# Pool-engine filler writes to pace the indirect row gathers

A Trainium2 kernel in raw Bass, reviewed for correctness before it was run.

## The reference

~~~python
import numpy as np
import jax
import jax.numpy as jnp
def _softmax(x, axis=-1):
    return jax.nn.softmax(x, axis=axis)
def _gelu(x):
    return jax.nn.gelu(x, approximate=True)
def _silu(x):
    return jax.nn.silu(x)
def _sigmoid(x):
    return jax.nn.sigmoid(x)
def _layernorm(x, axis=-1, eps=1e-05):
    m = jnp.mean(x, axis=axis, keepdims=True)
    v = jnp.var(x, axis=axis, keepdims=True)
    return (x - m) / jnp.sqrt(v + eps)
def _scatter_add(tgt, idx, src, axis=0):
    return tgt.at[idx].add(src)
def _segment_sum(src, seg, n):
    return jax.ops.segment_sum(src, seg, n)
kernel_name = 'mk_dlrm_tower_d1_rec_r8_ea8353'
def setup_inputs(seed: int=0):
    np.random.seed(seed)
    _w = jnp.asarray
    def _rec_inputs():
        import jax
        import jax.numpy as jnp
        _tk = jax.random.key(seed)
        ids = jnp.stack([jax.random.randint(jax.random.fold_in(_tk, 200 + f), (2048,), 0, v, jnp.int32) for f, v in enumerate([1000, 1250, 1250, 1250, 1250, 1000, 1250, 1000, 1250, 125000, 12500, 1000, 1250, 1000, 1000, 1000, 12500, 1250, 1000, 12500, 1250, 12500, 1250, 1000, 12500, 1000])], axis=1)
        tbl_0 = 0.05 * jax.random.normal(jax.random.fold_in(_tk, 500 + 0), (1000, 128), jnp.float32)
        tbl_1 = 0.05 * jax.random.normal(jax.random.fold_in(_tk, 500 + 1), (1250, 128), jnp.float32)
        tbl_2 = 0.05 * jax.random.normal(jax.random.fold_in(_tk, 500 + 2), (1250, 128), jnp.float32)
        tbl_3 = 0.05 * jax.random.normal(jax.random.fold_in(_tk, 500 + 3), (1250, 128), jnp.float32)
        tbl_4 = 0.05 * jax.random.normal(jax.random.fold_in(_tk, 500 + 4), (1250, 128), jnp.float32)
        tbl_5 = 0.05 * jax.random.normal(jax.random.fold_in(_tk, 500 + 5), (1000, 128), jnp.float32)
        tbl_6 = 0.05 * jax.random.normal(jax.random.fold_in(_tk, 500 + 6), (1250, 128), jnp.float32)
        tbl_7 = 0.05 * jax.random.normal(jax.random.fold_in(_tk, 500 + 7), (1000, 128), jnp.float32)
        tbl_8 = 0.05 * jax.random.normal(jax.random.fold_in(_tk, 500 + 8), (1250, 128), jnp.float32)
        tbl_9 = 0.05 * jax.random.normal(jax.random.fold_in(_tk, 500 + 9), (125000, 128), jnp.float32)
        tbl_10 = 0.05 * jax.random.normal(jax.random.fold_in(_tk, 500 + 10), (12500, 128), jnp.float32)
        tbl_11 = 0.05 * jax.random.normal(jax.random.fold_in(_tk, 500 + 11), (1000, 128), jnp.float32)
        tbl_12 = 0.05 * jax.random.normal(jax.random.fold_in(_tk, 500 + 12), (1250, 128), jnp.float32)
        tbl_13 = 0.05 * jax.random.normal(jax.random.fold_in(_tk, 500 + 13), (1000, 128), jnp.float32)
        tbl_14 = 0.05 * jax.random.normal(jax.random.fold_in(_tk, 500 + 14), (1000, 128), jnp.float32)
        tbl_15 = 0.05 * jax.random.normal(jax.random.fold_in(_tk, 500 + 15), (1000, 128), jnp.float32)
        tbl_16 = 0.05 * jax.random.normal(jax.random.fold_in(_tk, 500 + 16), (12500, 128), jnp.float32)
        tbl_17 = 0.05 * jax.random.normal(jax.random.fold_in(_tk, 500 + 17), (1250, 128), jnp.float32)
        tbl_18 = 0.05 * jax.random.normal(jax.random.fold_in(_tk, 500 + 18), (1000, 128), jnp.float32)
        tbl_19 = 0.05 * jax.random.normal(jax.random.fold_in(_tk, 500 + 19), (12500, 128), jnp.float32)
        tbl_20 = 0.05 * jax.random.normal(jax.random.fold_in(_tk, 500 + 20), (1250, 128), jnp.float32)
        tbl_21 = 0.05 * jax.random.normal(jax.random.fold_in(_tk, 500 + 21), (12500, 128), jnp.float32)
        tbl_22 = 0.05 * jax.random.normal(jax.random.fold_in(_tk, 500 + 22), (1250, 128), jnp.float32)
        tbl_23 = 0.05 * jax.random.normal(jax.random.fold_in(_tk, 500 + 23), (1000, 128), jnp.float32)
        tbl_24 = 0.05 * jax.random.normal(jax.random.fold_in(_tk, 500 + 24), (12500, 128), jnp.float32)
        tbl_25 = 0.05 * jax.random.normal(jax.random.fold_in(_tk, 500 + 25), (1000, 128), jnp.float32)
        _rk = jax.random.fold_in(_tk, 7)
        r_bottom_output = -0.000520686 + 1.00062 * jax.random.normal(jax.random.fold_in(_rk, 101), (2048, 128), jnp.float32)
        W_top1 = 0.0456912 * jax.random.normal(jax.random.fold_in(_tk, 801), (479, 512), jnp.float32)
        W_top2 = 0.0441942 * jax.random.normal(jax.random.fold_in(_tk, 802), (512, 256), jnp.float32)
        W_top3 = 0.0625 * jax.random.normal(jax.random.fold_in(_tk, 803), (256, 1), jnp.float32)
        b_top1 = jnp.zeros((512,), jnp.float32)
        b_top2 = jnp.zeros((256,), jnp.float32)
        return (r_bottom_output, ids, tbl_0, tbl_1, tbl_2, tbl_3, tbl_4, tbl_5, tbl_6, tbl_7, tbl_8, tbl_9, tbl_10, tbl_11, tbl_12, tbl_13, tbl_14, tbl_15, tbl_16, tbl_17, tbl_18, tbl_19, tbl_20, tbl_21, tbl_22, tbl_23, tbl_24, tbl_25, W_top1, b_top1, W_top2, b_top2, W_top3)
    r_bottom_output, ids, tbl_0, tbl_1, tbl_2, tbl_3, tbl_4, tbl_5, tbl_6, tbl_7, tbl_8, tbl_9, tbl_10, tbl_11, tbl_12, tbl_13, tbl_14, tbl_15, tbl_16, tbl_17, tbl_18, tbl_19, tbl_20, tbl_21, tbl_22, tbl_23, tbl_24, tbl_25, W_top1, b_top1, W_top2, b_top2, W_top3 = _rec_inputs()
    def _L0_rec_setup():
        import jax, jax.numpy as jnp
        import numpy as np
        NUM_FEATURES = 27
        _TRIU_I, _TRIU_J = np.triu_indices(NUM_FEATURES, k=1)
        key = jax.random.key(seed)
        k1, k2 = jax.random.split(key)
        bottom_output = jax.random.normal(k1, (2048, 128), dtype=jnp.float32)
        embeddings = jax.random.normal(k2, (2048, 26, 128), dtype=jnp.float32)
        return {'bottom_output': bottom_output, 'embeddings': embeddings}
    _L0_rec_all = _L0_rec_setup()
    _L0_rec_in = {k: v for k, v in _L0_rec_all.items() if k in ()}
    del _L0_rec_all
    return {'r_bottom_output': r_bottom_output, 'ids': ids, 'tbl_0': tbl_0, 'tbl_1': tbl_1, 'tbl_2': tbl_2, 'tbl_3': tbl_3, 'tbl_4': tbl_4, 'tbl_5': tbl_5, 'tbl_6': tbl_6, 'tbl_7': tbl_7, 'tbl_8': tbl_8, 'tbl_9': tbl_9, 'tbl_10': tbl_10, 'tbl_11': tbl_11, 'tbl_12': tbl_12, 'tbl_13': tbl_13, 'tbl_14': tbl_14, 'tbl_15': tbl_15, 'tbl_16': tbl_16, 'tbl_17': tbl_17, 'tbl_18': tbl_18, 'tbl_19': tbl_19, 'tbl_20': tbl_20, 'tbl_21': tbl_21, 'tbl_22': tbl_22, 'tbl_23': tbl_23, 'tbl_24': tbl_24, 'tbl_25': tbl_25, 'W_top1': W_top1, 'b_top1': b_top1, 'W_top2': W_top2, 'b_top2': b_top2, 'W_top3': W_top3}
def reference(r_bottom_output, ids, tbl_0, tbl_1, tbl_2, tbl_3, tbl_4, tbl_5, tbl_6, tbl_7, tbl_8, tbl_9, tbl_10, tbl_11, tbl_12, tbl_13, tbl_14, tbl_15, tbl_16, tbl_17, tbl_18, tbl_19, tbl_20, tbl_21, tbl_22, tbl_23, tbl_24, tbl_25, W_top1, b_top1, W_top2, b_top2, W_top3):
    import jax
    import jax.numpy as jnp
    def _L0_rec_ref(bottom_output, embeddings):
        import jax, jax.numpy as jnp
        import numpy as np
        NUM_FEATURES = 27
        _TRIU_I, _TRIU_J = np.triu_indices(NUM_FEATURES, k=1)
        all_emb = jnp.concatenate([bottom_output[:, None, :], embeddings], axis=1)
        gram = jnp.einsum('bfd,bgd->bfg', all_emb, all_emb)
        return gram[:, _TRIU_I, _TRIU_J]
    e = jnp.stack([tbl_0[ids[:, 0]], tbl_1[ids[:, 1]], tbl_2[ids[:, 2]], tbl_3[ids[:, 3]], tbl_4[ids[:, 4]], tbl_5[ids[:, 5]], tbl_6[ids[:, 6]], tbl_7[ids[:, 7]], tbl_8[ids[:, 8]], tbl_9[ids[:, 9]], tbl_10[ids[:, 10]], tbl_11[ids[:, 11]], tbl_12[ids[:, 12]], tbl_13[ids[:, 13]], tbl_14[ids[:, 14]], tbl_15[ids[:, 15]], tbl_16[ids[:, 16]], tbl_17[ids[:, 17]], tbl_18[ids[:, 18]], tbl_19[ids[:, 19]], tbl_20[ids[:, 20]], tbl_21[ids[:, 21]], tbl_22[ids[:, 22]], tbl_23[ids[:, 23]], tbl_24[ids[:, 24]], tbl_25[ids[:, 25]]], axis=1)
    z = _L0_rec_ref(r_bottom_output, e)
    z = z.reshape(z.shape[0], -1)
    h = jnp.concatenate([z, r_bottom_output], axis=1)
    h = jnp.maximum(h @ W_top1 + b_top1, 0.0)
    h = jnp.maximum(h @ W_top2 + b_top2, 0.0)
    y = h @ W_top3
    return y
_drawn_inputs = setup_inputs
def setup_inputs(seed=0):
    import zlib
    import numpy as np
    out = dict(_drawn_inputs(seed))
    spreads = {'b_top1': (0.0, 0.1), 'b_top2': (0.0, 0.1)}
    factors = {}
    for name, (base, spread) in spreads.items():
        noise = np.random.default_rng([zlib.crc32(name.encode()), seed]).standard_normal(out[name].shape)
        drawn = base * np.exp(spread * noise) if base else spread * noise
        out[name] = jnp.asarray(drawn.astype(out[name].dtype))
    for name, factor in factors.items():
        out[name] = (out[name] * factor).astype(out[name].dtype)
    return out
~~~

## The kernel before

This version passed the check below.

~~~python
from contextlib import ExitStack
import numpy as np
import concourse.bass as bass
from concourse import mybir
F32 = mybir.dt.float32
F32R = mybir.dt.float32r
I32 = mybir.dt.int32
ALU = mybir.AluOpType
ACT = mybir.ActivationFunctionType
P = 128
BATCH = 2048
D = 128
NTAB = 26
NF = NTAB + 1
TILES = BATCH // P
TB = 2
BLOCKS = TILES // TB
NB = TB * P
S = 4
Q = P // S
QB = TB * Q
UQ = 8
UNITS = Q // UQ
HALF = UNITS // 2
NB2 = 2 * NB
TWO = 2 * NF
K = (NF - 1) // 2
FC = 9
PC = FC * K
NC = NF // FC
GW = NF + K
H1, H2 = 512, 256
V = 1000
VP = 125
VC = V // VP
SPLIT = 2
RAW_PARTS = slice(0, 112), slice(112, VP)
SIDE = 5
PICKED = [18, 0, 5, 7, 11, 13, 14, 15, 23, 25]
X = len(PICKED)
assert X == 2 * SIDE
TABLE_AT = [f for f in range(NTAB) if f not in PICKED] + PICKED
X0 = NF - X
R = X0
ORDER = [0] + [f + 1 for f in TABLE_AT]
def cut(start, sizes, end):
    out = []
    for n in sizes:
        out.append(range(start, start + n))
        start += n
    assert start == end
    return out
ROWS = [cut(0, [4, 4, 4, 4, 1], X0), cut(0, [4, 4, 4, 3, 2], X0)]
PRES = cut(0, [2, 2, 1], SIDE)
PRE = len(PRES)
HOT = 2
STEPS = [("rows", 0, 0), ("staged", 0), ("gram", 1, 0), ("gram", 1, 1), ("staged", 1), ("pick", 0), ("rows", 0, 1),
         ("pick", 1), ("rows", 0, 2), ("pick", 2), ("rows", 0, 3), ("pick", 3), ("rows", 0, 4), ("pick", 4),
         ("dense", 0), ("gram", 0, 0), ("rows", 1, 0), ("gram", 0, 1), ("dense", 1), ("rows", 1, 1),
         ("rows", 1, 2), ("dense", 2), ("rows", 1, 3), ("rows", 1, 4), ("dense", 3)]
FIRST_STEPS = [("rows", 0, 0), ("pre", 0), ("pre", 1), ("rows", 0, 1), ("pre", 2), ("staged", 0),
               ("staged", 1), ("rows", 0, 2), ("pick", 0), ("rows", 0, 3), ("pick", 1), ("pick", 2), ("pick", 3),
               ("rows", 0, 4), ("pick", 4), ("gram", 0, 0), ("rows", 1, 0), ("gram", 0, 1), ("rows", 1, 1),
               ("rows", 1, 2), ("rows", 1, 3), ("rows", 1, 4)]
HIGH_AT = {None: (0, 1), ("rows", 0, 0): (2,), ("pre", 0): (3,), ("pre", 1): (4, 5), ("rows", 0, 1): (6,),
           ("pre", 2): (7,), ("rows", 0, 2): (8,), ("pick", 0): (9,)}
LOW_AT = {("pre", 0): (0, 1), ("pre", 1): (2, 3), ("pre", 2): (4, 5), ("pick", 0): (6,),
          ("pick", 1): (7,), ("pick", 2): (8,), ("pick", 3): (9,), ("pick", 4): ()}
LAST_STEPS = STEPS[:STEPS.index(("dense", 1)) + 1] + [
    ("bottom", 0), ("rows", 1, 1), ("rows", 1, 2), ("dense", 2), ("rows", 1, 3), ("dense", 3), ("rows", 1, 4),
    ("dense", 0, 0)]
GROUP_KINDS = "pick", "rows", "pre"
GROUP_AT = {step: n for n, step in enumerate(s for s in STEPS if s[0] in GROUP_KINDS)}
GROUP_FIRST = {step: n for n, step in enumerate(s for s in FIRST_STEPS if s[0] in GROUP_KINDS)}
GROUPS = len(GROUP_AT)
RING = 3
assert GROUPS % RING == 0 and PRE % RING == 0 and len(GROUP_FIRST) == GROUPS + PRE
assert list(GROUP_AT) == [s for s in LAST_STEPS if s[0] in GROUP_KINDS]
LAST_ROWS = [("rows", t, len(ROWS[t]) - 1) for t in range(TB)]
assert all(GROUP_FIRST[s] == PRE + GROUP_AT[s] for s in LAST_ROWS + [("pick", SIDE - 2), ("pick", SIDE - 1)])
def group(b, step):
    if isinstance(b, int) and b == 0:
        return GROUP_FIRST[step]
    return PRE + GROUPS * b + GROUP_AT[step]
def slot(b, step):
    return (GROUP_FIRST if isinstance(b, int) and b == 0 else GROUP_AT)[step] % RING
def feat_end(b, t):
    return group(b, LAST_ROWS[t] if t else ("pick", SIDE - 1)) + 1
MLP = 7
STORES = 2 * S * 16
SIGNALS = {("rows", 0, 0): (0,), ("pick", 0): (0, 5, 10), ("rows", 0, 1): (0,), ("pick", 1): (2, 7, 12),
           ("rows", 0, 2): (1,), ("pick", 2): (2, 7, 12), ("rows", 0, 3): (0,), ("pick", 3): (2, 7, 12),
           ("pick", 4): (0, 5, 10, 14), ("dense", 0): (1, 3), ("rows", 1, 0): (0,), ("dense", 1): (0, 3, 6),
           ("rows", 1, 1): (0,), ("dense", 2): (0, 2, 5), ("rows", 1, 3): (0,), ("dense", 3): (0,)}
FIRST_SIGNALS = {**{("pre", p): tuple(n for a in range(len(PRES[p])) for n in (16 * a + 3, 16 * a + 11))
                    for p in range(PRE)},
                 **{("pick", g): (0, 4, 8, 12) for g in range(SIDE)}, **{("rows", 1, k): (0,) for k in range(len(ROWS[1]))}}
SIGNALS_BLOCK = sum(len(SIGNALS.get(step, ())) for step in STEPS)
SIGNALS_FIRST = sum(len(FIRST_SIGNALS.get(step, ())) for step in FIRST_STEPS)
FREE = 7
assert SIGNALS_BLOCK == TB * (X0 - 1) and set(STEPS[:STEPS.index(("pick", SIDE - 2)) + 1]) <= set(LAST_STEPS)
def signals_ahead(b, t, j):
    if b == 0:
        return (X0 - 1) * t + j - FREE
    if b == 1 and t == 0:
        return min(TB * (X0 - 1) - FREE + j, SIGNALS_FIRST)
    return SIGNALS_FIRST + SIGNALS_BLOCK * (b - 1) + (j if t else j - (X0 - 1))
RUNS = BLOCKS + 1
LAST_LOADS = {"sp": [(0, 0), (0, 1), (1, 0), (2, 0)], "pool": [(0, 3), (1, 3), (1, 2), (2, 3)],
              "act": [(0, 2), (1, 1), (2, 1), (2, 2)]}
assert sorted(sum(LAST_LOADS.values(), [])) == [(c, s) for c in range(NC) for s in range(S)]
def pair_rows():
    rows = []
    for f in range(NF):
        for k in range(1, K + 1):
            a, b = sorted((ORDER[f], ORDER[(f + k) % NF]))
            rows.append(a * NF - a * (a + 1) // 2 + b - a - 1)
    return rows
def wait(eng, sem, value):
    if isinstance(value, int) and value <= 0:
        return
    eng.wait_ge(sem, value)
def tower(nc, bottom, idx_rows, idx_cols, idx_pre, tables, w1p, w1b, b1, w2, b2, w3, consts, out):
    with ExitStack() as ctx:
        def sb(name, shape, dt=F32):
            return ctx.enter_context(nc.sbuf_tensor(name, shape, dt))
        def sem(name):
            return ctx.enter_context(nc.semaphore(name))
        const = sb("const", [P, P + VC])
        ident = const[:, 0:P]
        w1p_sb = sb("w1p_sb", [PC, NC, H1])
        w1b_sb = sb("w1b_sb", [P, H1])
        w2_sb = sb("w2_sb", [P, H1 // P, H2])
        w3_sb = sb("w3_sb", [P, H2 // P])
        b1_sb = sb("b1_sb", [P, H1 // P])
        b2_sb = sb("b2_sb", [P, H2 // P])
        parts = sb("parts", [VP, X, SPLIT, VC, D], F32R)
        work = sb("work", [P, 2 * VC * D])
        raw = work[0:VP, :].rearrange("p (n c d) -> p n c d", n=2, c=VC)
        idx = [sb(f"idx{t}", [P, R - 1], I32) for t in range(TB)]
        rows = [sb(f"rows{t}", [P, R, D]) for t in range(TB)]
        feat = [sb(f"feat{t}", [P, Q, S, NF]) for t in range(TB)]
        ids32 = sb("ids32", [P, (SIDE - 1) * NB2], I32)
        staged = sb("staged", [P, SIDE, TB, P])
        ids_pre = staged[:, :, :, :].rearrange("p f t n -> p (f t n)").bitcast(I32)
        onehot = [sb(f"onehot{h}", [VP, VC, NB2], F32R) for h in range(HOT)]
        gram = sb("gram", [P, TWO, QB])
        gram_last = gram[:, :, :].rearrange("p g q -> p (g q)").rearrange("p (t g q) -> p t g q", t=TB, g=TWO)
        pairs = sb("pairs", [PC, NC, S, QB])
        pairs_last = [rows[t][0:PC, 0:NC, :].rearrange("p c (s q) -> p c s q", s=S) for t in range(TB)]
        h1 = work[:, 0:H1 // P * NB].rearrange("p (c n) -> p c n", n=NB)
        h2 = work[:, H1 // P * NB:(H1 + H2) // P * NB].rearrange("p (c n) -> p c n", n=NB)
        rest = (H1 + H2) // P * NB
        botT = work[:, rest:rest + NB].rearrange("p (s t q) -> p s t q", s=S, t=TB)
        y = work[0:1, rest + NB:rest + 2 * NB]
        scratch = nc.dram_tensor("scratch", (BLOCKS - 1, S, NF + 1, GW, QB), F32, kind="Internal").ap()
        scratch_last = nc.dram_tensor("scratch_last", (TB, S, NF + 1, GW, Q), F32, kind="Internal").ap()
        turn_ps = ctx.enter_context(nc.psum_tensor("turn_ps", [P, RING, 4, P], F32))
        gram_ps = ctx.enter_context(nc.psum_tensor("gram_ps", [P, 2, 512], F32))
        rows_at = ctx.enter_context(nc.psum_tensor("rows_at", [P, VC], F32))
        mlp_ps = ctx.enter_context(nc.psum_tensor("mlp_ps", [P, 2, 2, NB], F32))
        const_in = sem("const_in")
        weights_in = sem("weights_in")
        raw_in = [sem(f"raw_in{n}") for n in range(2)]
        part_hi = sem("part_hi")
        part_lo = sem("part_lo")
        pad_zero = sem("pad_zero")
        rows_at_in = sem("rows_at_in")
        idx_in = [sem(f"idx_in{t}") for t in range(TB)]
        bottom_in = [sem(f"bottom_in{t}") for t in range(TB)]
        pre_in = sem("pre_in")
        ids_in = [sem(f"ids_in{h}") for h in range(2)]
        gathered = [[sem(f"gathered{t}_{k}") for k in range(len(ROWS[t]))] for t in range(TB)]
        step_done = sem("step_done")
        group_done = sem("group_done")
        group_out = sem("group_out")
        staged_out = sem("staged_out")
        onehot_done = sem("onehot_done")
        unit_done = sem("unit_done")
        unit_out = sem("unit_out")
        gram_stored = sem("gram_stored")
        pairs_in = [sem(f"pairs_in{c}") for c in range(NC)]
        last_pairs_in = [sem(f"last_pairs_in{c}") for c in range(NC)]
        last_pairs_by = {by: [sem(f"last_pairs_{by}{c}") for c in range(NC)] for by in LAST_LOADS}
        bot_done = sem("bot_done")
        mlp_done = sem("mlp_done")
        mlp_out = sem("mlp_out")
        y_stored = sem("y_stored")
        block = ctx.enter_context(nc.Block())
        def pair_rows_of(scratch_of, c, s):
            flat = scratch_of[s, :, :, :].rearrange("f g q -> (f g) q")
            at = FC * c * (GW + 1) + 1
            return flat[at:at + FC * (GW + 1), :].rearrange("(f g) n -> f g n", g=GW + 1)[:, 0:K, :]
        def hot(odd, g):
            return onehot[(PRE + SIDE * odd + g) % HOT]
        def load_last_pairs(eng, by):
            eng.wait_ge(gram_stored, STORES * RUNS)
            for c, s in LAST_LOADS[by]:
                eng.dma_start(pairs_last[TB - 1][:, c, s, :], pair_rows_of(scratch_last[TB - 1], c, s))\
                   .then_inc(last_pairs_by[by][c], 16)
        @block.sync
        def _(sp):
            def load_ids(b):
                if not isinstance(b, int) or b:
                    wait(sp, onehot_done, PRE + SIDE * b)
                cols = slice(0, (SIDE - 1) * NB2)
                sp.dma_start(ids32[:, cols], idx_cols[b][:, cols].to_broadcast((P, (SIDE - 1) * NB2)))                  .then_inc(ids_in[0], 16)
            def load_late_ids(b):
                sp.wait_ge(onehot_done, PRE + SIDE * b + 1)
                sp.dma_start(ids32[:, 0:NB2], idx_cols[b][:, (SIDE - 1) * NB2:].to_broadcast((P, NB2)))                  .then_inc(ids_in[1], 16)
            def load_tile(b, t):
                T = TB * b + t
                if not isinstance(b, int) or b:
                    wait(sp, group_done, group(b - 1, LAST_ROWS[t]) + 1)
                sp.dma_start(idx[t][:, :], idx_rows[T]).then_inc(idx_in[t], 16)
                sp.dma_start(rows[t][:, 0, :], bottom[T]).then_inc(bottom_in[t], 16)
            def store_gram(tiles, gram_of, scratch_of):
                sp.wait_ge(unit_out, UNITS * tiles)
                for s in range(S):
                    at = s % 2 * NF
                    own = slice(s // 2 * 64 + at, s // 2 * 64 + at + NF)
                    sp.dma_start(scratch_of[s, 0:NF, 0:NF, :], gram_of[own, at:at + NF, :]).then_inc(gram_stored, 16)
                    sp.dma_start(scratch_of[s, 0:NF, NF:GW, :], gram_of[own, at:at + K, :]).then_inc(gram_stored, 16)
            def load_pairs(stores, pairs_of, scratch_of, bottoms, loaded):
                sp.wait_ge(gram_stored, STORES * stores)
                wait(sp, bot_done, bottoms)
                for c in range(NC):
                    for s in range(S):
                        sp.dma_start(pairs_of(c, s), pair_rows_of(scratch_of, c, s)).then_inc(loaded[c], 16)
            def store_block(b):
                store_gram(TB * (b + 1), gram, scratch[b])
            def load_block(b):
                load_pairs(b + 1, lambda c, s: pairs[:, c, s, :], scratch[b], b + 1, pairs_in)
            def load_raw(n):
                wait(sp, part_lo, n - 1)
                rows_of = tables[PICKED[n]].rearrange("(p c) d -> p c d", p=VP)
                for part in RAW_PARTS:
                    sp.dma_start(raw[part, n % 2, :, :], rows_of[part, :, :]).then_inc(raw_in[n % 2], 16)
            load_tile(0, 0)
            sp.dma_start(const[:, :], consts).then_inc(const_in, 16)
            sp.dma_start(ids_pre[:, :], idx_pre.to_broadcast((P, SIDE * NB))).then_inc(pre_in, 16)
            load_raw(0)
            load_raw(1)
            load_tile(0, 1)
            load_ids(0)
            for n in range(2, X):
                load_raw(n)
            for dst, src in ((w1p_sb, w1p), (w1b_sb, w1b), (w2_sb, w2), (w3_sb, w3), (b1_sb, b1), (b2_sb, b2)):
                sp.dma_start(dst[:], src).then_inc(weights_in, 16)
            load_late_ids(0)
            load_ids(1)
            load_tile(1, 0)
            load_tile(1, 1)
            def block(b):
                store_block(b - 1)
                load_late_ids(b)
                load_block(b - 1)
                load_tile(b + 1, 0)
                load_ids(b + 1)
                load_tile(b + 1, 1)
            with sp.Fori(1, BLOCKS - 1) as i:
                block(i)
            store_block(BLOCKS - 2)
            load_late_ids(BLOCKS - 1)
            load_block(BLOCKS - 2)
            for t in range(TB):
                store_gram(TB * (BLOCKS - 1) + t + 1, gram_last[:, t, :, :], scratch_last[t])
                if t == 0:
                    load_pairs(BLOCKS, lambda c, s: pairs_last[0][:, c, s, :], scratch_last[0], 0, last_pairs_in)
            load_last_pairs(sp, "sp")
            sp.wait_ge(y_stored, 16 * RUNS)
        @block.gpsimd
        def _(pool):
            def gather_tile(b, t):
                pool.wait_ge(idx_in[t], 16 * (b + 1))
                if b:
                    pool.wait_ge(group_done, group(b - 1, LAST_ROWS[t]) + 1)
                for k, rows_of in enumerate(ROWS[t]):
                    for j in rows_of:
                        if j == 0:
                            continue
                        wait(pool, step_done, signals_ahead(b, t, j))
                        pool.indirect_dma_start(
                            rows[t][:, j, :], None, tables[TABLE_AT[j - 1]],
                            bass.IndirectOffsetOnAxis(ap=idx[t][:, j - 1:j], axis=0)).then_inc(gathered[t][k], 16)
            for b in range(BLOCKS):
                for t in range(TB):
                    gather_tile(b, t)
            load_last_pairs(pool, "pool")
        @block.tensor
        def _(pe):
            def group_slot(b, step):
                wait(pe, group_out, group(b, step) - RING + 1)
            def signal(b, step, n, instruction):
                if n in (FIRST_SIGNALS if isinstance(b, int) and b == 0 else SIGNALS).get(step, ()):
                    instruction.then_inc(step_done, 1)
                return instruction
            def turn_rows(b, t, k):
                step = "rows", t, k
                group_slot(b, step)
                if k == 0:
                    pe.wait_ge(bottom_in[t], 16 * (b + 1))
                pe.wait_ge(gathered[t][k], 16 * len([j for j in ROWS[t][k] if j]) * (b + 1))
                for a, j in enumerate(ROWS[t][k]):
                    last = signal(b, step, a, pe.transpose(turn_ps[:, slot(b, step), a, :], rows[t][:, j, :], ident))
                last.then_inc(group_done, 1)
            def pick(b, step, x, bank, moving, a=0):
                for c in range(VC):
                    for m in range(SPLIT):
                        last = signal(b, step, (VC * a + c) * SPLIT + m,
                                      pe.matmul(bank, parts[:, x, m, c, :], moving[:, c, :],
                                                start=(c == 0 and m == 0), stop=(c == VC - 1 and m == SPLIT - 1)))
                return last
            def pick_first(p):
                step = "pre", p
                group_slot(0, step)
                pe.wait_ge(onehot_done, p + 1)
                for a, x in enumerate(PRES[p]):
                    pe.wait_ge(part_lo, x + 1)
                    last = pick(0, step, x, turn_ps[:, slot(0, step), 2 * a:2 * a + 2, :],
                                onehot[p % HOT][:, :, a * NB:(a + 1) * NB], a)
                last.then_inc(group_done, 1)
            def pick_rows(b, odd, g, n):
                step = "pick", g
                x = g if odd else SIDE + g
                group_slot(b, step)
                pe.wait_ge(onehot_done, PRE + SIDE * b + g + 1)
                if isinstance(b, int) and b == 0:
                    pe.wait_ge(part_lo, x + 1)
                pick(b, step, x, turn_ps[:, slot(b, step), 0:n // P, :], hot(odd, g)[:, :, 0:n]).then_inc(group_done, 1)
            def gram_unit(b, t, u):
                T = TB * b + t
                if u == 0:
                    pe.wait_ge(group_out, feat_end(b, t))
                    pe.wait_ge(staged_out, TB * b + t + 1)
                wait(pe, unit_out, UNITS * T + u - 1)
                for r in range(UQ):
                    for h in range(2):
                        two = feat[t][:, u * UQ + r, 2 * h:2 * h + 2, :]
                        last = pe.matmul(gram_ps[h * 64:h * 64 + TWO, u % 2, r * TWO:(r + 1) * TWO], two, two,
                                         start=(r == 0), stop=True, skip_group_check=True)
                last.then_inc(unit_done, 1)
            def gram_half(b, t, half):
                for u in range(half * HALF, (half + 1) * HALF):
                    gram_unit(b, t, u)
            def dense(run, layer, t=None):
                n = NB if t is None else P
                if layer == 0:
                    pe.wait_ge(bot_done, run + 1)
                    if t is not None:
                        pe.wait_ge(mlp_out, MLP * run)
                    bot = botT[:, :, :, :].rearrange("d s t q -> d (s t q)") if t is None else botT[:, :, t, :]
                    for j in range(4):
                        last = pe.matmul(mlp_ps[:, j // 2, j % 2, 0:n], w1b_sb[:, j * P:(j + 1) * P], bot,
                                         start=(j % 2 == 0), stop=False, skip_group_check=True)
                        if t is None:
                            signal(None, ("dense", 0), j, last)
                elif layer == 1:
                    for c in range(NC):
                        if t is None:
                            pe.wait_ge(pairs_in[c], 16 * S * (run + 1))
                        elif t == 0:
                            pe.wait_ge(last_pairs_in[c], 16 * S)
                        else:
                            for by, loads in LAST_LOADS.items():
                                pe.wait_ge(last_pairs_by[by][c], 16 * len([1 for load in loads if load[0] == c]))
                        chunk = pairs[:, c, :, :] if t is None else pairs_last[t][:, c, :, :]
                        for j in range(4):
                            last = pe.matmul(mlp_ps[:, j // 2, j % 2, 0:n], w1p_sb[:, c, j * P:(j + 1) * P],
                                             chunk.rearrange("p s q -> p (s q)"),
                                             start=False, stop=(c == NC - 1), skip_group_check=True)
                            if c == NC - 1:
                                last.then_inc(mlp_done, 1)
                            elif t is None:
                                signal(None, ("dense", 1), 4 * c + j, last)
                elif layer == 2:
                    for j in range(2):
                        for c in range(4):
                            if j == 0:
                                pe.wait_ge(mlp_out, MLP * run + max(2, c + 1))
                            last = pe.matmul(mlp_ps[:, j, 0, 0:n], w2_sb[:, c, j * P:(j + 1) * P], h1[:, c, 0:n],
                                             start=(c == 0), stop=(c == 3))
                            if t is None and c < 3:
                                signal(None, ("dense", 2), 4 * j + c, last)
                        last.then_inc(mlp_done, 1)
                else:
                    for c in range(2):
                        pe.wait_ge(mlp_out, MLP * run + 5 + c)
                        last = pe.matmul(mlp_ps[0:1, 0, 0, 0:n], w3_sb[:, c:c + 1], h2[:, c, 0:n],
                                         start=(c == 0), stop=(c == 1))
                        if t is None and c == 0:
                            signal(None, ("dense", 3), c, last)
                    last.then_inc(mlp_done, 1)
            def block_steps(b, odd, steps, n=NB2):
                for kind, *step in steps:
                    if kind == "pick":
                        pick_rows(b, odd, *step, n)
                    elif kind == "pre":
                        pick_first(*step)
                    elif kind == "rows":
                        turn_rows(b, *step)
                    elif kind == "gram":
                        gram_half(b - step[0], *step)
                    elif kind == "dense":
                        dense(b - 1 if len(step) == 1 else b, *step)
            pe.wait_ge(const_in, 16)
            pe.wait_ge(pad_zero, 2)
            block_steps(0, 0, FIRST_STEPS)
            pe.wait_ge(weights_in, 16 * 6)
            with pe.Fori(1, BLOCKS // 2) as i:
                block_steps(2 * i - 1, 1, STEPS)
                block_steps(2 * i, 0, STEPS)
            block_steps(BLOCKS - 1, 1, LAST_STEPS, NB)
            for u in range(UNITS):
                gram_unit(BLOCKS - 1, 1, u)
            for layer in (1, 2, 3):
                dense(BLOCKS - 1, layer, 0)
            for layer in range(4):
                dense(RUNS - 1, layer, 1)
        @block.scalar
        def _(act):
            def staged_copy(b, odd, t):
                wait(act, unit_done, UNITS * (TB * (b - 1) + t + 1))
                wait(act, bot_done, b)
                if isinstance(b, int) and b == 0:
                    act.wait_ge(group_out, group(0, ("pre", PRE - 1)) + 1)
                else:
                    act.wait_ge(group_out, group(b - 1, ("pick", SIDE - 1)) + 1)
                at = X0 + (SIDE if odd else 0)
                act.activation(feat[t][:, :, :, at:at + SIDE].rearrange("d q s f -> d f s q"),
                               staged[:, :, t, :].rearrange("d f (s q) -> d f s q", s=S), ACT.Copy)\
                   .then_inc(staged_out, 1)
            def rows_copy(b, t, k):
                step, rows_of = ("rows", t, k), ROWS[t][k]
                act.wait_ge(group_done, group(b, step) + 1)
                wait(act, unit_done, UNITS * (TB * (b - 1) + t + 1))
                wait(act, bot_done, b)
                act.activation(feat[t][:, :, :, rows_of.start:rows_of.stop].rearrange("d q s f -> d f s q"),
                               turn_ps[:, slot(b, step), 0:len(rows_of), :].rearrange("d f (s q) -> d f s q", s=S),
                               ACT.Copy).then_inc(group_out, 1)
            def first_copy(p):
                step = "pre", p
                act.wait_ge(group_done, group(0, step) + 1)
                act.activation(staged[:, PRES[p].start:PRES[p].stop, :, :],
                               turn_ps[:, slot(0, step), 0:TB * len(PRES[p]), :]
                               .rearrange("d (f t) n -> d f t n", t=TB), ACT.Copy).then_inc(group_out, 1)
            def picks_copy(b, odd, g, n):
                step = "pick", g
                bank = turn_ps[:, slot(b, step), :, :]
                at = X0 + (g if odd else SIDE + g)
                act.wait_ge(group_done, group(b, step) + 1)
                act.wait_ge(staged_out, TB * (b + 1))
                for t in range(TB):
                    last = act.activation(feat[t][:, :, :, at].rearrange("d q s -> d s q"),
                                          bank[:, t, :].rearrange("d (s q) -> d s q", s=S), ACT.Copy)
                if n == NB2:
                    last = act.activation(staged[:, g, :, :], bank[:, TB:2 * TB, :], ACT.Copy)
                last.then_inc(group_out, 1)
            def bottom_copy(run, groups, tiles):
                act.wait_ge(group_out, groups)
                for t in tiles:
                    last = act.activation(botT[:, :, t, :], feat[t][:, :, :, 0].rearrange("d q s -> d s q"), ACT.Copy)
                last.then_inc(bot_done, 1)
            def dense_copy(run, layer, t=None):
                n = NB if t is None else P
                for j in {0: (), 1: range(4), 2: range(4, 6), 3: range(6, 7)}[layer]:
                    act.wait_ge(mlp_done, MLP * run + (j // 2 * 2 + 2 if layer == 1 else j + 1))
                    if layer == 1:
                        last = act.activation(h1[:, j, 0:n], mlp_ps[:, j // 2, j % 2, 0:n], ACT.Relu,
                                              bias=b1_sb[:, j:j + 1])
                    elif layer == 2:
                        last = act.activation(h2[:, j - 4, 0:n], mlp_ps[:, j - 4, 0, 0:n], ACT.Relu,
                                              bias=b2_sb[:, j - 4:j - 3])
                    elif t is None:
                        wait(act, y_stored, 16 * run)
                        last = act.activation(y.rearrange("p (t s q) -> p s t q", s=S, t=TB),
                                              mlp_ps[0:1, 0, 0, :].rearrange("p (s t q) -> p s t q", s=S, t=TB),
                                              ACT.Copy)
                    else:
                        act.wait_ge(y_stored, 16 * run)
                        last = act.activation(y[:, t * P:(t + 1) * P], mlp_ps[0:1, 0, 0, 0:P], ACT.Copy)
                    last.then_inc(mlp_out, 1)
                if layer == 3:
                    samples = slice(0, NB) if t is None else slice(t * P, (t + 1) * P)
                    act.wait_ge(mlp_out, MLP * (run + 1))
                    act.dma_start(out[:, run if t is None else BLOCKS - 1, samples], y[:, samples])\
                       .then_inc(y_stored, 16)
            def block_steps(b, odd, steps, n=NB2):
                for kind, *step in steps:
                    if kind == "rows":
                        rows_copy(b, *step)
                    elif kind == "pick":
                        picks_copy(b, odd, *step, n)
                    elif kind == "pre":
                        first_copy(*step)
                    elif kind == "staged":
                        staged_copy(b, odd, *step)
                    elif kind == "dense":
                        dense_copy(b - 1 if len(step) == 1 else b, *step)
                    elif kind == "bottom":
                        bottom_copy(b, feat_end(b, 0), step)
            def cut_high(n):
                act.wait_ge(raw_in[n % 2], 16 * len(RAW_PARTS) * (n // 2 + 1))
                act.activation(parts[:, n, 0, :, :], raw[:, n % 2, :, :], ACT.Copy).then_inc(part_hi, 1)
            for n in HIGH_AT[None]:
                cut_high(n)
            for step in FIRST_STEPS:
                block_steps(0, 0, [step])
                for n in HIGH_AT.get(step, ()):
                    cut_high(n)
            bottom_copy(0, PRE + GROUPS, range(TB))
            act.wait_ge(weights_in, 16 * 6)
            with act.Fori(1, BLOCKS // 2) as i:
                for odd in (1, 0):
                    b = 2 * i - odd
                    block_steps(b, odd, STEPS)
                    bottom_copy(b, PRE + GROUPS * (b + 1), range(TB))
            block_steps(BLOCKS - 1, 1, LAST_STEPS, NB)
            bottom_copy(RUNS - 1, PRE + GROUPS * BLOCKS, (1,))
            for layer in (1, 2, 3):
                dense_copy(BLOCKS - 1, layer, 0)
            load_last_pairs(act, "act")
            for layer in (1, 2, 3):
                dense_copy(RUNS - 1, layer, 1)
        @block.vector
        def _(dve):
            def compare(onehot_of, ids_of):
                n = onehot_of.shape[2]
                dve.tensor_tensor(onehot_of, ids_of.rearrange("p (o n) -> p o n", o=1).to_broadcast((VP, VC, n)),
                                  rows_at[0:VP, :].rearrange("p (c o) -> p c o", o=1).to_broadcast((VP, VC, n)),
                                  ALU.is_equal).then_inc(onehot_done, 1)
            def first_onehots(p):
                if p >= HOT:
                    dve.wait_ge(group_done, group(0, ("pre", p - HOT)) + 1)
                cols = slice(PRES[p].start * NB, PRES[p].stop * NB)
                compare(onehot[p % HOT][:, :, 0:cols.stop - cols.start], ids_pre[0:VP, cols])
            def onehots(b, odd, g, n):
                dve.wait_ge(ids_in[g // (SIDE - 1)], 16 * (b + 1))
                if g >= HOT:
                    dve.wait_ge(group_done, group(b, ("pick", g - HOT)) + 1)
                elif isinstance(b, int) and b == 0:
                    dve.wait_ge(group_done, group(0, ("pre", PRE + g - HOT)) + 1)
                else:
                    dve.wait_ge(group_done, group(b - 1, ("pick", SIDE + g - HOT)) + 1)
                compare(hot(odd, g)[:, :, 0:n], ids32[0:VP, g % (SIDE - 1) * NB2:g % (SIDE - 1) * NB2 + n])
            def gram_copy(T, t, gram_of):
                if t == 0:
                    wait(dve, gram_stored, STORES // 2 * T)
                for u in range(UNITS):
                    dve.wait_ge(unit_done, UNITS * T + u + 1)
                    dve.tensor_copy(gram_of[:, :, u * UQ:(u + 1) * UQ],
                                    gram_ps[:, u % 2, 0:UQ * TWO].rearrange("p (q g) -> p g q", g=TWO))                       .then_inc(unit_out, 1)
            def cut_low(n):
                dve.wait_ge(part_hi, n + 1)
                dve.tensor_tensor(parts[:, n, 1, :, :], raw[:, n % 2, :, :], parts[:, n, 0, :, :], ALU.subtract)\
                   .then_inc(part_lo, 1)
            def block_steps(b, odd, last_tile=gram[:, :, 0:Q], n=NB2):
                for g in range(HOT):
                    onehots(b, odd, g, n)
                gram_copy(2 * b - 1, 1, gram[:, :, Q:QB])
                for g in range(HOT, SIDE):
                    onehots(b, odd, g, n)
                gram_copy(2 * b, 0, last_tile)
            for u in range(2):
                dve.memset(gram_ps[:, u, :], 0.0).then_inc(pad_zero, 1)
            dve.wait_ge(const_in, 16)
            dve.tensor_copy(rows_at[:, :], const[:, P:P + VC]).then_inc(rows_at_in, 1)
            dve.wait_ge(rows_at_in, 1)
            dve.wait_ge(pre_in, 16)
            for (kind, step), lows in LOW_AT.items():
                if kind == "pre":
                    first_onehots(step)
                else:
                    onehots(0, 0, step, NB2)
                for n in lows:
                    cut_low(n)
            gram_copy(0, 0, gram[:, :, 0:Q])
            with dve.Fori(1, BLOCKS // 2) as i:
                block_steps(2 * i - 1, 1)
                block_steps(2 * i, 0)
            block_steps(BLOCKS - 1, 1, gram_last[:, 0, :, :], NB)
            gram_copy(TILES - 1, 1, gram_last[:, 1, :, :])
def kernel(**inputs):
    import concourse.bacc as bacc
    from concourse.bass_utils import run_bass_kernel_spmd
    nc = bacc.Bacc("TRN2", target_bir_lowering=False, num_devices=1)
    arrays = {}
    def given(name, a):
        a = np.ascontiguousarray(a)
        arrays[name] = a
        return nc.dram_tensor(name, a.shape, mybir.dt.from_np(a.dtype), kind="ExternalInput").ap()
    ids = np.asarray(inputs["ids"])
    w1 = np.asarray(inputs["W_top1"])
    npairs = NF * K
    bottom = given("bottom", np.asarray(inputs["r_bottom_output"]).reshape(TILES, P, D))
    idx_rows = given("idx_rows", ids[:, TABLE_AT[:R - 1]].reshape(TILES, P, R - 1))
    cols = ids[:, PICKED].reshape(BLOCKS, NB, X).transpose(0, 2, 1)
    two = np.stack([np.stack([cols[b, SIDE * (1 - b % 2):][:SIDE], cols[(b + 1) % BLOCKS, SIDE * (1 - b % 2):][:SIDE]], 1)
                    for b in range(BLOCKS)])
    idx_cols = given("idx_cols", two.reshape(BLOCKS, 1, SIDE * NB2))
    idx_pre = given("idx_pre", cols[0, 0:SIDE].reshape(1, SIDE * NB))
    tables = [given(f"tbl_{f}", inputs[f"tbl_{f}"]) for f in range(NTAB)]
    w1p = given("w1p", w1[pair_rows()].reshape(NC, PC, H1).transpose(1, 0, 2))
    w1b = given("w1b", w1[npairs:])
    b1 = given("b1", np.asarray(inputs["b_top1"]).reshape(H1 // P, P).T)
    w2 = given("w2", np.asarray(inputs["W_top2"]).reshape(H1 // P, P, H2).transpose(1, 0, 2))
    b2 = given("b2", np.asarray(inputs["b_top2"]).reshape(H2 // P, P).T)
    w3 = given("w3", np.asarray(inputs["W_top3"]).reshape(H2 // P, P).T)
    consts = np.zeros((P, P + VC), np.float32)
    consts[:, 0:P] = np.eye(P)
    consts[:, P:] = VC * np.arange(P)[:, None] + np.arange(VC)[None, :]
    consts = given("consts", consts)
    out = nc.dram_tensor("out", (1, BLOCKS, NB), F32, kind="ExternalOutput").ap()
    tower(nc, bottom, idx_rows, idx_cols, idx_pre, tables, w1p, w1b, b1, w2, b2, w3, consts, out)
    r = run_bass_kernel_spmd(nc, [arrays], core_ids=[0])
    return r.results[0]["out"].reshape(BATCH, 1)
~~~

## The change

The change spaces out the indirect gathers issued from the Pool queue, so that descriptor generation comes in a steadier stream instead of bursts. Before each gather, Pool fills a small scratch tile, `spacer`, with zeros. Nothing reads the tile, and its width, `SPACE`, sets the length of the gap. Each fill raises its own semaphore, `spaced`, and the gather's existing waits and increments stay as they were.

~~~diff
--- before.py
+++ after.py
@@ -105,8 +105,9 @@
     if b == 1 and t == 0:
         return min(TB * (X0 - 1) - FREE + j, SIGNALS_FIRST)
     return SIGNALS_FIRST + SIGNALS_BLOCK * (b - 1) + (j if t else j - (X0 - 1))
 RUNS = BLOCKS + 1
+SPACE = 128
 LAST_LOADS = {"sp": [(0, 0), (0, 1), (1, 0), (2, 0)], "pool": [(0, 3), (1, 3), (1, 2), (2, 3)],
               "act": [(0, 2), (1, 1), (2, 1), (2, 2)]}
 assert sorted(sum(LAST_LOADS.values(), [])) == [(c, s) for c in range(NC) for s in range(S)]
 def pair_rows():
@@ -126,8 +127,9 @@
             return ctx.enter_context(nc.sbuf_tensor(name, shape, dt))
         def sem(name):
             return ctx.enter_context(nc.semaphore(name))
         const = sb("const", [P, P + VC])
+        spacer = sb("spacer", [P, SPACE])
         ident = const[:, 0:P]
         w1p_sb = sb("w1p_sb", [PC, NC, H1])
         w1b_sb = sb("w1b_sb", [P, H1])
         w2_sb = sb("w2_sb", [P, H1 // P, H2])
@@ -171,8 +173,9 @@
         pre_in = sem("pre_in")
         ids_in = [sem(f"ids_in{h}") for h in range(2)]
         gathered = [[sem(f"gathered{t}_{k}") for k in range(len(ROWS[t]))] for t in range(TB)]
         step_done = sem("step_done")
+        spaced = sem("spaced")
         group_done = sem("group_done")
         group_out = sem("group_out")
         staged_out = sem("staged_out")
         onehot_done = sem("onehot_done")
@@ -279,8 +282,9 @@
                     for j in rows_of:
                         if j == 0:
                             continue
                         wait(pool, step_done, signals_ahead(b, t, j))
+                        pool.memset(spacer[:, :], 0.0).then_inc(spaced, 1)
                         pool.indirect_dma_start(
                             rows[t][:, j, :], None, tables[TABLE_AT[j - 1]],
                             bass.IndirectOffsetOnAxis(ap=idx[t][:, j - 1:j], axis=0)).then_inc(gathered[t][k], 16)
             for b in range(BLOCKS):
~~~

## The check

The check is the build for the chip, then a run in the instruction-level simulator with its race detector on. The run must end, and the outputs must be finite and agree with the reference within bounds. The ways it can end:

A. it passes
B. a data race: two accesses to the same memory (SBUF, PSUM or DRAM) that nothing orders, a PSUM bank conflict among them
C. a semaphore race: a wait that different increments can meet, or an increment or clear that is not ordered with a wait and can change what the wait sees
D. deadlock or hang: instructions wait on each other for ever, whether the build finds the cycle, the simulator stops, or the run times out
E. NaN or inf turns up in an output or on the way
F. wrong values: finite, but they differ from the reference by more than the check allows
G. a read of memory that was never written or still holds another tile's data, or an access out of bounds
H. the build refuses the kernel: no space, an operand or instruction that the hardware rules do not allow, or a check of the builder such as low-precision accumulation
I. the chip stops the program with an error

## The review, before the run

**What is new.** There is one SBUF tensor, one semaphore, and one Pool instruction before each gather: `pool.memset(spacer[:, :], 0.0).then_inc(spaced, 1)`.

**`spacer`, the doubtful place.** Pool is its only writer and nothing reads it. The same 512 bytes on all 128 partitions are written 8 blocks × 2 tiles × 16 gathers = 256 times. `spaced` is raised each time, but no `wait_ge(spaced, …)` exists on any engine, so the increment orders nothing.

The waits between two fills do not help either. `signals_ahead(0, 0, j)` returns j − 7, and `wait` drops values at or below zero. The first seven gathers, j = 1..7, therefore run as fill, DMA, fill, DMA with no semaphore wait between fills. Later `step_done` waits come from PE, and PE never waits on `spaced`. The DMA between two fills signals `gathered[t][k]`, which Pool does not wait on.

On silicon this overlap looks harmless. Each Q7 core serves its own 16 partitions of every instruction and starts the next after finishing its share. Two fills of the same shape thus land in order per core, and both write zero.

The check is about declared ordering, however. The Trainium skill's GPSIMD Engine Reference says that completion of a Pool instruction does not hold back the next one.

The passing kernel guards same-engine hazards explicitly:
- ACT waits `act.wait_ge(staged_out, TB * (b + 1))` before overwriting `staged`, which ACT itself read.
- ACT waits `wait(act, bot_done, b)` before rewriting feature column 0, which ACT's `bottom_copy` read.
- DVE waits `dve.wait_ge(rows_at_in, 1)` on its own copy.

No unguarded write-after-write on ACT, DVE or Pool was found in the earlier version. PE accumulation into one PSUM bank is the only repeated unguarded write, and it is naturally a special case. Whether the detector accepts program order for Pool write-after-write is the open question; the earlier code gives no precedent that it does.

**SBUF space.** Bytes per partition:
- `parts` 81920, `onehot` 32768, `feat` 27648, `rows` 17408, `gram` 13824
- `work` 8192, `ids32` 8192, `w1p_sb` 6144, `staged` 5120, `w2_sb` 4096, `pairs` 3072, `w1b_sb` 2048
- `const` 544, `idx` 128, small weights 32

The sum is 211136. With `spacer` it is 211648, against roughly 212992 usable. This is tight, but it fits with room for padding.

**Addresses.** Later tensors move by 512 bytes. All start at partition 0 and keep element alignment. No view depends on an absolute address.

**Operand rules.** A float32 memset of an SBUF tile is ordinary Pool work. It does not touch PSUM.

**Semaphores.** `spaced` reaches 256, while `gram_stored` already reaches 1152. Only Pool increments it and nobody waits, so no wait can be met by the wrong increment. The kernel holds well under the 256 semaphores on the core, of which some are reserved. Unconsumed increments already occur on `step_done`.

**Deadlock.** No wait was added. Pool issues the same gathers in the same order, and `gathered` counts are unchanged. A slower Pool only delays PE.

**Gather destinations.** `rows[t][:, j, :]` is still protected by `group_done` across blocks, and `idx_in` still precedes every index read. The tail's `pairs_last` view of `rows` is untouched.

**Values.** `spacer` feeds nothing. The float32r split, one-hot picks, Gram matrix and MLP are unchanged, and no new uninitialised read exists.

**Port contention.** Pool and DVE share an SBUF port pair. That affects time only.

**Least trust:** consecutive `pool.memset(spacer[:, :], 0.0)` instructions on one buffer with no wait on `spaced`.

A 41%, B 50%, C 2%, D 1%, E 0.5%, F 1%, G 0.5%, H 3%, I 1%

Forecast: B

## The result

The version failed with a data race.

~~~text
RaceCondition: Single-core race (core 0)
WRITE(spacer) without proper synchronization with prior op WRITE(spacer) which is Pool instruction #5, but this WRITE is only synchronized with Pool instructions through #4.
Prior Instruction I-342 :  PL Memset wait:S[idx_in0]>=16 out=[dt.float32@spacer_set:[[128, 128], [1, 128]]] mode=Const constant=0  update:S[spaced]++1
Current Instruction I-346 :  PL Memset out=[dt.float32@spacer_set:[[128, 128], [1, 128]]] mode=Const constant=0  update:S[spaced]++1
~~~

## The repair

A later version passed the same check. Against the failing version:

~~~diff
--- before.py
+++ after.py
@@ -79,11 +79,11 @@
 LAST_ROWS = [("rows", t, len(ROWS[t]) - 1) for t in range(TB)]
 assert all(GROUP_FIRST[s] == PRE + GROUP_AT[s] for s in LAST_ROWS + [("pick", SIDE - 2), ("pick", SIDE - 1)])
 def group(b, step):
-    if isinstance(b, int) and b == 0:
+    if b == 0:
         return GROUP_FIRST[step]
     return PRE + GROUPS * b + GROUP_AT[step]
 def slot(b, step):
-    return (GROUP_FIRST if isinstance(b, int) and b == 0 else GROUP_AT)[step] % RING
+    return (GROUP_FIRST if b == 0 else GROUP_AT)[step] % RING
 def feat_end(b, t):
     return group(b, LAST_ROWS[t] if t else ("pick", SIDE - 1)) + 1
 MLP = 7
@@ -118,7 +118,7 @@
             rows.append(a * NF - a * (a + 1) // 2 + b - a - 1)
     return rows
 def wait(eng, sem, value):
-    if isinstance(value, int) and value <= 0:
+    if value <= 0:
         return
     eng.wait_ge(sem, value)
 def tower(nc, bottom, idx_rows, idx_cols, idx_pre, tables, w1p, w1b, b1, w2, b2, w3, consts, out):
@@ -204,7 +204,7 @@
         @block.sync
         def _(sp):
             def load_ids(b):
-                if not isinstance(b, int) or b:
+                if b:
                     wait(sp, onehot_done, PRE + SIDE * b)
                 cols = slice(0, (SIDE - 1) * NB2)
                 sp.dma_start(ids32[:, cols], idx_cols[b][:, cols].to_broadcast((P, (SIDE - 1) * NB2)))                  .then_inc(ids_in[0], 16)
@@ -213,7 +213,7 @@
                 sp.dma_start(ids32[:, 0:NB2], idx_cols[b][:, (SIDE - 1) * NB2:].to_broadcast((P, NB2)))                  .then_inc(ids_in[1], 16)
             def load_tile(b, t):
                 T = TB * b + t
-                if not isinstance(b, int) or b:
+                if b:
                     wait(sp, group_done, group(b - 1, LAST_ROWS[t]) + 1)
                 sp.dma_start(idx[t][:, :], idx_rows[T]).then_inc(idx_in[t], 16)
                 sp.dma_start(rows[t][:, 0, :], bottom[T]).then_inc(bottom_in[t], 16)
@@ -261,8 +261,8 @@
                 load_tile(b + 1, 0)
                 load_ids(b + 1)
                 load_tile(b + 1, 1)
-            with sp.Fori(1, BLOCKS - 1) as i:
-                block(i)
+            for b in range(1, BLOCKS - 1):
+                block(b)
             store_block(BLOCKS - 2)
             load_late_ids(BLOCKS - 1)
             load_block(BLOCKS - 2)
@@ -283,6 +283,7 @@
                         if j == 0:
                             continue
                         wait(pool, step_done, signals_ahead(b, t, j))
+                        wait(pool, spaced, TB * (X0 - 1) * b + (X0 - 1) * t + j - 1)
                         pool.memset(spacer[:, :], 0.0).then_inc(spaced, 1)
                         pool.indirect_dma_start(
                             rows[t][:, j, :], None, tables[TABLE_AT[j - 1]],
@@ -296,7 +297,7 @@
             def group_slot(b, step):
                 wait(pe, group_out, group(b, step) - RING + 1)
             def signal(b, step, n, instruction):
-                if n in (FIRST_SIGNALS if isinstance(b, int) and b == 0 else SIGNALS).get(step, ()):
+                if n in (FIRST_SIGNALS if b == 0 else SIGNALS).get(step, ()):
                     instruction.then_inc(step_done, 1)
                 return instruction
             def turn_rows(b, t, k):
@@ -329,7 +330,7 @@
                 x = g if odd else SIDE + g
                 group_slot(b, step)
                 pe.wait_ge(onehot_done, PRE + SIDE * b + g + 1)
-                if isinstance(b, int) and b == 0:
+                if b == 0:
                     pe.wait_ge(part_lo, x + 1)
                 pick(b, step, x, turn_ps[:, slot(b, step), 0:n // P, :], hot(odd, g)[:, :, 0:n]).then_inc(group_done, 1)
             def gram_unit(b, t, u):
@@ -411,7 +412,7 @@
             pe.wait_ge(pad_zero, 2)
             block_steps(0, 0, FIRST_STEPS)
             pe.wait_ge(weights_in, 16 * 6)
-            with pe.Fori(1, BLOCKS // 2) as i:
+            for i in range(1, BLOCKS // 2):
                 block_steps(2 * i - 1, 1, STEPS)
                 block_steps(2 * i, 0, STEPS)
             block_steps(BLOCKS - 1, 1, LAST_STEPS, NB)
@@ -426,7 +427,7 @@
             def staged_copy(b, odd, t):
                 wait(act, unit_done, UNITS * (TB * (b - 1) + t + 1))
                 wait(act, bot_done, b)
-                if isinstance(b, int) and b == 0:
+                if b == 0:
                     act.wait_ge(group_out, group(0, ("pre", PRE - 1)) + 1)
                 else:
                     act.wait_ge(group_out, group(b - 1, ("pick", SIDE - 1)) + 1)
@@ -514,7 +515,7 @@
                     cut_high(n)
             bottom_copy(0, PRE + GROUPS, range(TB))
             act.wait_ge(weights_in, 16 * 6)
-            with act.Fori(1, BLOCKS // 2) as i:
+            for i in range(1, BLOCKS // 2):
                 for odd in (1, 0):
                     b = 2 * i - odd
                     block_steps(b, odd, STEPS)
@@ -542,7 +543,7 @@
                 dve.wait_ge(ids_in[g // (SIDE - 1)], 16 * (b + 1))
                 if g >= HOT:
                     dve.wait_ge(group_done, group(b, ("pick", g - HOT)) + 1)
-                elif isinstance(b, int) and b == 0:
+                elif b == 0:
                     dve.wait_ge(group_done, group(0, ("pre", PRE + g - HOT)) + 1)
                 else:
                     dve.wait_ge(group_done, group(b - 1, ("pick", SIDE + g - HOT)) + 1)
@@ -579,7 +580,7 @@
                 for n in lows:
                     cut_low(n)
             gram_copy(0, 0, gram[:, :, 0:Q])
-            with dve.Fori(1, BLOCKS // 2) as i:
+            for i in range(1, BLOCKS // 2):
                 block_steps(2 * i - 1, 1)
                 block_steps(2 * i, 0)
             block_steps(BLOCKS - 1, 1, gram_last[:, 0, :, :], NB)
~~~

## Which parts matter

Each of these was run through the same check:

- only the part of the repair at lines 82 to 86 (from `if isinstance(b, int) and b == 0:`) of the failing version: was refused by the build ("ValueError: Cannot take boolean of RuntimeValue at compile time! Try & or | instead /   line 265, in _: block(i) /   line 261, in block: load_tile(b + 1, 0)")
- only the part of the repair at lines 121 to 207 (from `if isinstance(value, int) and value <= 0:`) of the failing version: was refused by the build ("ValueError: Cannot take boolean of RuntimeValue at compile time! Try & or | instead /   line 204, in tower: @block.sync /   line 265, in _: block(i)")
- only the part of the repair at lines 216 to 286 (from `if not isinstance(b, int) or b:`) of the failing version: passed the check
- only the part of the repair at lines 299 to 332 (from `if n in (FIRST_SIGNALS if isinstance(b, int) and b == 0 else SIGNALS).`) of the failing version: was refused by the build ("ValueError: Cannot take boolean of RuntimeValue at compile time! Try & or | instead /   line 415, in _: block_steps(2 * i - 1, 1, STEPS) /   line 405, in block_steps: turn_rows(b, *step)")
- only the part of the repair at lines 414 to 429 (from `with pe.Fori(1, BLOCKS // 2) as i:`) of the failing version: was refused by the build ("ValueError: Cannot take boolean of RuntimeValue at compile time! Try & or | instead /   line 424, in tower: @block.scalar /   line 520, in _: block_steps(b, odd, STEPS)")
- only the part of the repair at lines 517 to 582 (from `with act.Fori(1, BLOCKS // 2) as i:`) of the failing version: failed with a data race, as before

## Why

**The fault.** Pool is the only writer of `spacer`. It writes the whole tile before every gather:

`pool.memset(spacer[:, :], 0.0).then_inc(spaced, 1)`

The increment on `spaced` marks the end of each fill, but no engine in the failing version waits on `spaced`. The next fill of the same bytes is therefore not ordered after the previous one.

**The first two fills.** In `gather_tile(0, 0)`, Pool executes `pool.wait_ge(idx_in[t], 16 * (b + 1))`, which is a wait for 16. The loop skips j = 0.

For j = 1, `signals_ahead(0, 0, 1)` is 16·0 + 1 − 7 = −6. `wait` returns without emitting anything for a value at or below zero, so the first fill carries only the `idx_in0` wait. That matches I-342 in the message, `wait:S[idx_in0]>=16`.

For j = 2 the value is −5 and is dropped too. The second fill therefore has no wait at all, which matches I-346. Between the two fills stands only the gather for j = 1, and it raises `gathered[0][0]`, on which Pool never waits.

The detector counts I-342 as Pool instruction #5 and finds I-346 synchronized only through #4. Both write `spacer_set`, so it reports an unsynchronized write after a write. Program order within the Pool queue did not count as an ordering.

**What removes it.** The repair adds one line in front of the fill:

`wait(pool, spaced, TB * (X0 - 1) * b + (X0 - 1) * t + j - 1)`

With `TB` = 2 and `X0` = 17 the value is 32·b + 16·t + j − 1, which is exactly the number of fills issued before this one.
- The first fill computes 0, so no wait is emitted.
- The second waits for 1.
- The last (b = 7, t = 1, j = 16) waits for 224 + 16 + 15 = 255, out of 256 fills.

Only Pool raises `spaced`, by 1 per fill, so each wait is met only when all earlier fills have finished. The added wait cannot deadlock, because it depends only on fills earlier in the same queue. This is a real ordering, not a way to hide the access from the detector.

**What the part runs decide.** The part at lines 216 to 286 passed alone. It holds three edits: the `if b:` in `load_tile`, the SP loop turned from `Fori` into `range`, and the new wait. The first two are in the SP stream and put nothing between two Pool fills. The wait by itself was not run.

The part at lines 517 to 582, which unrolls the ACT and DVE loops, raced as before, so unrolling those loops does not remove the fault.

The other four parts were refused with "Cannot take boolean of RuntimeValue at compile time!". They drop `isinstance` guards while some `Fori` still passes a runtime value. Those refusals say nothing about the race. They show that these guards cannot be dropped while a `Fori` still reaches them. The reverse does not hold: the parts at lines 216 to 286 and 517 to 582 unroll loops and build with other guards left in place. None of these edits is needed for the cure. `gather_tile` already runs under `for b in range(BLOCKS)`, so its wait value is a plain integer.

**What is not settled.** The kernel before, which has no fill, passed the check. Rotating several spacer tiles was not run. No run shows whether the fills pace the gathers as intended, or what the added wait costs.

## On a chip

Probably only the checker objects: every fill writes zeros over the same tile and nothing reads it, so no result can change. The Trainium skill's GPSIMD Engine Reference adds that each Q7 core serves its own 16 partitions and starts the next instruction as soon as it finishes its share, which suggests that two equal-shaped fills stay in order per partition. This rests on the code and that page; nothing was run on a chip.

## The review in hindsight

The forecast B was right, and the review named the faulty statement and the run of unwaited fills, j = 1..7, whose first two are the reported pair. The deciding step was the arithmetic that `signals_ahead(0, 0, j)` "returns j − 7, and `wait` drops values at or below zero", joined with the observation that no engine waits on `spaced`. Together they show consecutive fills with nothing between them but a DMA whose semaphore Pool never reads.

The review also kept apart two questions that are easily merged: whether the overlap harms anything, and whether it is ordered. The harmless zeros did not pull it to A.

One weakness is in the supporting evidence. The three quoted guards, `staged_out`, `bot_done` and `rows_at_in`, protect a write after a read, a write after a read and a read after a write. None is a same-engine write after a write, so they could not settle that case, and 41% stayed on A. The stronger ground was the rule the review cited itself: completion of a Pool instruction does not hold back the next one, so an ordering has to come from a wait or an explicit drain.

## What to carry to other kernels

When a change adds an instruction that repeatedly writes a scratch tile, check what orders each write after the previous one, even on a single engine and even if nothing reads the tile. A `then_inc` orders nothing until some engine waits on that semaphore. Evaluate computed waits for the first trips with real numbers, because a helper that drops values at or below zero can leave the first instructions with no wait at all. Here, with one writer and a semaphore that only its writes raise, waiting for the count of earlier writes gave the missing write-after-write order. A tile that is also read needs its reads ordered as well.
